# A change to a kernel

A Trainium2 kernel in Tile for eight cores. Each change is traced through the code before it is run; then its result is given, and at the end why.

## The inputs

From the reference program:

~~~python
kernel_name = 'mk_adaln_d1_jaxref_r4_b65933'
~~~

The reference program's inputs, by name, type and shape, before any split over the cores:

~~~text
L0_attn_x: bfloat16 [1, 2048, 512]
L0_attn_Wq: bfloat16 [512, 512]
L0_attn_Wk: bfloat16 [128, 512]
L0_attn_Wv: bfloat16 [128, 512]
L0_attn_Wo: bfloat16 [512, 512]
L0_ffn_router_w: bfloat16 [512, 64]
L0_ffn_router_bias: bfloat16 [64]
L0_ffn_wg: bfloat16 [64, 512, 128]
L0_ffn_wu: bfloat16 [64, 512, 128]
L0_ffn_wd: bfloat16 [64, 128, 512]
L0_ffn_swg: bfloat16 [2, 512, 512]
L0_ffn_swu: bfloat16 [2, 512, 512]
L0_ffn_swd: bfloat16 [2, 512, 512]
L0_c: bfloat16 [1, 512]
L0_wmod: bfloat16 [512, 3072]
~~~

## The kernel

This version passes the check below. Parts that the changes do not touch are left out, as marked.

~~~python
import contextlib
import numpy as np
import ml_dtypes
import concourse.bass as bass
import concourse.tile as tile
from concourse import mybir
from concourse.libnrt import PhysicalAddress, get_dma_mask_from_physical, logical_to_physical_core_id
BF = mybir.dt.bfloat16
F32 = mybir.dt.float32
F16 = mybir.dt.float16
I32 = mybir.dt.int32
ACT = mybir.ActivationFunctionType
OP = mybir.AluOpType
# ... lines 14 to 16 left out
W = 16
X = 8
NX = 8 * X
XU = X
WX = 4
# ... lines 22 to 25 left out
def _tables():
# ... lines 27 to 60 left out
    percore = np.concatenate(
        [msink.reshape(8, 128, 256), ones.reshape(8, 128, 256), keep, pw.reshape(8, 128, NX)],
        axis=2,
    ).astype(bf)
    iw = np.broadcast_to((BIG + np.arange(W))[:, None], (W, 64)).reshape(-1)
    ix = (WX * np.arange(X)[None, None, :] + np.arange(WX)[:, None, None] + 1 + np.zeros((1, 8, 1))).reshape(-1)
    half = np.broadcast_to(np.concatenate([iw, ix])[None], (128, 1024 + NX * WX)).astype(np.float16)
    e = np.arange(64)
    blk = ((e[:, None] // 8 == e[None, :] // 8) & (e[:, None] < e[None, :])).astype(np.float32)
    xc = np.where(np.arange(8)[None, :, None] == (e // 8)[:, None, None], np.arange(X)[None, None, :], -100).reshape(64, NX)
    thr = np.broadcast_to(W + WX * np.arange((128 - W) // WX)[None], (64, (128 - W) // WX))
# ... lines 72 to 74 left out
def kernel(tc, ins, outs):
# ... lines 76 to 87 left out
    NT = (128 - W) // WX
    with (
        tc.sbuf_pool(name="cst", bufs=1) as cst,
        tc.sbuf_pool(name="wrk", bufs=1) as wrk,
        tc.sbuf_pool(name="rot", bufs=2) as rot,
        tc.psum_pool(name="ps", bufs=1) as ps,
        contextlib.ExitStack() as scopes,
    ):
        att_scope = tc.sbuf_pool(name="att", bufs=1)
        att = att_scope.__enter__()
        def psA(name, dt=F32):
            n = 1024 if dt == F32 else 2048
            return ps.tile([128, n], dt, tag="A", bufs=2, name=name)
        def psB(name, dt=F32):
            n = 512 if dt == F32 else 1024
            return ps.tile([128, n], dt, tag="B", bufs=4, name=name)
        nc.scalar.preload_act_table_set("natural_log_exp_and_others")
        wkr = att.tile([128, 2, 512], BF, name="wkr")
        wqr = att.tile([128, 4, 512], BF, tag="wqr", name="wqr")
        wm = [att.tile([128, 4, 512], BF, name="wm%d" % j) for j in range(6)]
# ... lines 108 to 131 left out
        cco = cst.tile([128, 514 + NX], BF, name="cco")
# ... lines 133 to 138 left out
        wor = att.tile([128, 4, 512], BF, name="wor")
# ... lines 140 to 148 left out
        chf = cst.tile([128, 1024 + NX * WX], F16, name="chf")
# ... lines 150 to 152 left out
        ce = cst.tile([64, 64 + NX + NT + 1], F32, name="ce")
        nc.sync.dma_start(out=ce[:], in_=d_e64[:, :])
        blk = ce[:, 0:64]
        xc = ce[:, 64 : 64 + NX]
        thr = ce[:, 64 + NX : 64 + NX + NT]
        elc = ce[:, 64 + NX + NT :]
# ... lines 159 to 179 left out
        mx = [att.tile([128, 128], BF, name="mx%d" % q) for q in range(2)]
# ... lines 181 to 185 left out
        def fill(ap, n):
            for _ in range(n):
                nc.tensor.matmul(ap, lhsT=zero[:, 0:128], rhs=zero[:, 0 : ap.shape[-1]], start=True, stop=True)
        fill(warm[:, 0:512], 13)
# ... lines 190 to 199 left out
        nc.vector.tensor_tensor(out=sc[:], in0=cf[:], in1=rc[:], op=OP.mult)
        shl = wrk.tile([128, 4, 2], BF, name="shl")
        nc.vector.tensor_copy(shl[:, :, 0], sc[:])
        nc.vector.tensor_tensor(out=shl[:, :, 1], in0=sc[:], in1=shl[:, :, 0], op=OP.subtract)
        def mod_mm(pm, n, j, strided):
            for ch in range(4):
                cols = slice(ch, 512, 4) if strided else slice(ch * 128, ch * 128 + 128)
                for k in range(4):
                    nc.tensor.matmul(
                        pm[:, 8 * n + 2 * ch : 8 * n + 2 * ch + 2],
# ... lines 210 to 222 left out
        xn = att.tile([128, 5, 512], BF, name="xn")
        def ln1_stats(t):
            st = rot.tile([128, 6], F32, name="st1", bufs=4)
# ... lines 226 to 228 left out
        def ln1_rstd(a, b):
            lnv = rot.tile([128, 5], F32, name="lnv")
# ... lines 231 to 234 left out
        def ln1_norm_act(t):
            nc.vector.tensor_scalar(
                out=nb1[:, t : t + 1], in0=mv1[:, t, 0:1], scalar1=rs1[:, t : t + 1], scalar2=-1.0, op0=OP.mult, op1=OP.mult
            )
            nc.scalar.activation(xn[:, t, :], xt[:, t, :], ACT.Identity, scale=rs1[:, t : t + 1], bias=nb1[:, t : t + 1])
        def ln1_norm(t, eng):
            n = 32 if t == 4 else 128
            eng.tensor_scalar(
                out=xn[0:n, t, :], in0=xt[0:n, t, :], scalar1=mv1[0:n, t, 0:1], scalar2=rs1[0:n, t : t + 1],
                op0=OP.subtract, op1=OP.mult,
            )
        wqT = att.tile([128, 4, 512], BF, name="wqT")
        hT = att.tile([128, 4, 544], BF, name="hT")
        wkT = att.tile([128, 4, 2, 128], BF, name="wkT")
        def wk_transpose():
# ... lines 250 to 253 left out
            nc.scalar.activation(
                wkT[:].rearrange("p c h n -> p h c n"),
                pt[:].rearrange("p (h n) -> p h n", h=2)[:, :, 0:512].rearrange("p h (c n) -> p h c n", c=4),
                ACT.Copy,
            )
        ph = [psB("pt_h", BF) for c in range(4)]
# ... lines 260 to 272 left out
        fill(warm[:, 0:512], 3)
        h_transpose(2)
        h_transpose(3)
        fill(warm[:, 0:512], 6)
# ... lines 277 to 292 left out
        def wqT_copy(c):
            wo_ = wqT[:, c, :].rearrange("p (g v d) -> p g v d", g=4, v=4)
            wi_ = pwq[:, c * 512 : (c + 1) * 512].rearrange("p (v g d) -> p g v d", g=4, v=4)
            if c < 2:
                nc.scalar.activation(wo_, wi_, ACT.Copy)
            else:
                nc.vector.tensor_copy(wo_, wi_)
        ca = wrk.tile([128, 4], F32, name="ca")
        nc.vector.tensor_scalar(out=ca[:], in0=m1[:, 4:8], scalar1=1.0, scalar2=None, op0=OP.add)
        for c in range(4):
            if c % 2 == 0:
                nc.vector.tensor_scalar(
                    out=hT[:, c, :], in0=ph[c][:, 0:544], scalar1=ca[:, c : c + 1], scalar2=m1[:, c : c + 1], op0=OP.mult, op1=OP.add
                )
            else:
                nc.scalar.activation(hT[:, c, :], ph[c][:, 0:544], ACT.Identity, scale=ca[:, c : c + 1], bias=m1[:, c : c + 1])
        for c in (0, 2, 1, 3):
# ... lines 310 to 316 stand in the diff
        k0 = wrk.tile([128, 1], F32, name="k0")
        nc.vector.tensor_tensor(out=k0[:], in0=pk[:, 512:513], in1=cco[:, 513:514], op=OP.mult)
        nc.scalar.activation(kT[:, 256:512], pk[:, 256:512], ACT.Copy)
        keep = wrk.tile([128, 1], F32, name="keep")
        nc.gpsimd.tensor_copy(keep[:], cco[:, 512:513])
        for n0, n1 in ((0, 256), (512, 544)):
            nc.vector.tensor_scalar(out=kT[:, n0:n1], in0=pk[:, n0:n1], scalar1=keep[:], scalar2=k0[:], op0=OP.mult, op1=OP.add)
        qT = att.tile([128, 4, 256], BF, name="qT")
        for g2 in range(2):
            pq = psB("pq")
            for gg in range(2):
                g = 2 * g2 + gg
                for c in range(4):
                    nc.tensor.matmul(
                        pq[:, gg * 256 : (gg + 1) * 256],
                        lhsT=wqT[:, c, g * 128 : (g + 1) * 128],
                        rhs=hT[:, c, 256:512],
                        start=(c == 0),
                        stop=(c == 3),
                    )
            qo = qT[:, 2 * g2 : 2 * g2 + 2, :].rearrange("p g q -> p (g q)")
            if g2 == 0:
# ... lines 339 to 352 stand in the diff
        x1 = wrk.tile([128, 2, 512], F32, name="x1")
        def max_unit(qt, u, fill=True):
            k2, g = u // 4, u % 4
            pA = psA("pS")
            base = qt * 128
            def s_mm(c0, c1, k0, start, stop):
                for kk in range(2):
                    r = slice(32 * (2 * k2 + kk), 32 * (2 * k2 + kk) + 32)
                    nc.tensor.matmul(
                        pA[:, kk * 512 + c0 : kk * 512 + c1],
                        lhsT=qT[r, g, base : base + 128],
                        rhs=kT[r, k0 : k0 + c1 - c0],
# ... lines 365 to 367 left out
            if fill:
# ... lines 369 to 385 left out
        def max_end(qt, k2):
            pt = psB("pt_m", BF)
            r = slice(64 * k2, 64 * k2 + 64)
            nc.tensor.transpose(pt[r, 0:128], mx[qt][:, r], ident)
            nc.vector.scalar_tensor_tensor(
                out=R[qt][r, :].rearrange("p (g q) -> p g q", g=4),
# ... lines 392 to 395 left out
                op1=OP.mult,
            )
        def exp_unit(qt, u, wide):
# ... lines 399 to 404 left out
            else:
                os = [psB("pSTa")[:], psB("pSTb")[:]]
# ... lines 407 to 409 left out
            for kk in range(2):
                r = slice(32 * (2 * k2 + kk), 32 * (2 * k2 + kk) + 32)
                nc.tensor.matmul(os[kk], lhsT=onesL[r, var, :], rhs=R[qt][r, :], start=False, stop=True)
# ... lines 413 to 417 left out
            if kb != 1:
                sg_ = 1 if kb == 0 else -1
                po = pT[qt][:, kb, 2 * k2 : 2 * k2 + 2, :].rearrange("p a (g q) -> p (a g) q", g=4)
                nc.gpsimd.affine_select(
                    out=po, in_=po, pattern=[[0, 8], [-sg_, 128]], compare_op=OP.is_ge, fill=0.0, base=-1 if kb == 0 else 0,
                    channel_multiplier=sg_,
                )
        def sink_unit(qt):
            pB = psB("pSs")
# ... lines 427 to 431 left out
            for kv in range(4):
                r = slice(32 * kv, 32 * kv + 32)
                nc.tensor.matmul(pB[r, :], lhsT=onesL[r, 0, 0:32], rhs=R[qt][r, :], start=False, stop=False)
# ... lines 435 to 441 left out
        def yz_alloc(qt):
            YZ[qt] = (psB("pY"), psB("pZ"))
        def yz_unit(qt, kb, first, last):
# ... lines 445 to 451 left out
            for kv in range(4):
                r = slice(32 * kv, 32 * kv + 32)
                if kb < 3:
                    nc.tensor.matmul(pY[r, :], lhsT=V[:, qt + kb, r], rhs=pT[qt][:, kb, kv, :], start=first, stop=last)
                else:
                    nc.tensor.matmul(pY[r, :], lhsT=V[r, 4, 0:32], rhs=pTs[qt][r, :], start=first, stop=last)
        def att_out(qt):
            pY, pZ = YZ[qt]
            lz = rot.tile([128, 512], F32, name="lz", bufs=1)
            nc.scalar.activation(lz[:], pZ[:], ACT.Ln)
            rec = rot.tile([128, 512], F32, name="rec", bufs=1)
            nc.scalar.activation(rec[:], lz[:], ACT.Exp, scale=-1.0)
            yT = rot.tile([128, 4, 128], BF, name="yT")
            nc.vector.tensor_tensor(out=yT[:].rearrange("p g q -> p (g q)"), in0=pY[:], in1=rec[:], op=OP.mult)
            return yT
        def wo_transpose(g):
            pt = psB("pt_wo", BF)
            for t in range(4):
                nc.tensor.transpose(pt[:, t * 128 : (t + 1) * 128], wop[:, t, g, :], ident)
            nc.scalar.activation(woT[:, g, :], pt[:, 0:512], ACT.Copy)
        def mod_part(pm, n, j, strided, chs):
            for ch in chs:
                cols = slice(ch, 512, 4) if strided else slice(ch * 128, ch * 128 + 128)
                for k in range(4):
                    nc.tensor.matmul(
                        pm[:, 8 * n + 2 * ch : 8 * n + 2 * ch + 2],
                        lhsT=wm[j][:, k, cols],
                        rhs=shl[:, k, :],
                        start=(k == 0),
                        stop=(k == 3),
                    )
        max_unit(0, 0)
# ... lines 484 to 489 stand in the diff
        nc.gpsimd.tensor_scalar(out=sgn[:], in0=m2[:], scalar1=0.0, scalar2=-0.5, op0=OP.is_ge, op1=OP.add)
        ab = wrk.tile([128, 4], F32, name="ab")
        nc.gpsimd.tensor_tensor(out=ab[:], in0=m2[:], in1=sgn[:], op=OP.mult)
        nc.gpsimd.tensor_scalar(out=ab[:], in0=ab[:], scalar1=0.125, scalar2=4.0, op0=OP.max, op1=OP.mult)
        gab = wrk.tile([128, 4], F32, name="gab")
        nc.gpsimd.tensor_tensor(out=gab[:], in0=ab[:], in1=sgn[:], op=OP.mult)
        pv4 = psB("pv4")
        for c in range(4):
            for kv in range(4):
                r = slice(32 * kv, 32 * kv + 32)
                nc.tensor.matmul(pv4[r, 0:32], lhsT=hT[:, c, 512:544], rhs=wkT[:, c, 1, r], start=(c == 0), stop=(c == 3))
        nc.scalar.activation(V[:, 4, 0:32], pv4[:, 0:32], ACT.Copy)
        woT = wrk.tile([128, 4, 512], BF, tag="woT", name="woT")
        wop = att.tile([128, 4, 4, 128], BF, tag="wqr", name="wop")
        for t in range(4):
            nc.scalar.activation(
                wop[:, t, :, :].rearrange("p g (v d) -> p g v d", v=4),
                wor[:, t, :].rearrange("p (v g d) -> p g v d", v=4, g=4),
                ACT.Copy,
# ... lines 509 to 520 left out
        pgb = psB("pgb")
# ... lines 522 to 539 left out
        gbs = rot.tile([128, 512], F32, tag="rec", bufs=1, name="gbs")
        nc.vector.tensor_scalar(out=gbs[:], in0=pgb[:], scalar1=0.0, scalar2=-0.5, op0=OP.is_ge, op1=OP.add)
        nc.vector.tensor_tensor(out=gb[:], in0=pgb[:], in1=gbs[:], op=OP.mult)
# ... lines 543 to 545 left out
        nc.vector.scalar_tensor_tensor(out=gb[:], in0=gb[:], scalar=0.125, in1=gbs[:], op0=OP.max, op1=OP.mult)
        nc.gpsimd.tensor_scalar(out=gb[:], in0=gb[:], scalar1=4.0, scalar2=None, op0=OP.mult)
        pm3 = psB("pm3")
# ... lines 549 to 556 left out
        exp_unit(0, 5, False)
        mod_part(pm3, 1, 4, True, (2, 3))
        m3 = mod_sum(pm3, 2, "m3")
        sb_ = m3[:, 0:4]
        cb_ = wrk.tile([128, 4], F32, name="cb_")
        nc.vector.tensor_scalar(out=cb_[:], in0=m3[:, 4:8], scalar1=1.0, scalar2=None, op0=OP.add)
        sbh = wrk.tile([128, 4, 2], BF, name="sbh")
        nc.vector.tensor_copy(sbh[:, :, 0], sb_)
        nc.vector.tensor_tensor(out=sbh[:, :, 1], in0=sb_, in1=sbh[:, :, 0], op=OP.subtract)
        rwm = wrk.tile([128, 4, 64], F32, name="rwm")
        for k in range(4):
            nc.gpsimd.tensor_scalar(out=rwm[:, k, :], in0=rwf[:, k, :], scalar1=cb_[:, k : k + 1], scalar2=None, op0=OP.mult)
# ... lines 569 to 576 stand in the diff
        yz_unit(0, 0, True, False)
        max_unit(1, 6, False)
        exp_unit(1, 1, False)
        yz_unit(0, 1, False, False)
        yz_unit(0, 2, False, False)
        max_unit(1, 7, False)
        exp_unit(1, 2, False)
        yz_unit(0, 3, False, True)
        max_end(1, 1)
        psbw = psB("psbw")
        for k in range(4):
            for i in range(2):
# ... lines 589 to 594 left out
        def wd_scale(i, eng):
            eng.tensor_tensor(out=wd[:, i, :], in0=wd[:, i, :], in1=gb[:], op=OP.mult)
        mv2 = wrk.tile([128, 2, 2], F32, name="mv2")
        xn2 = wrk.tile([128, 2, 512], F32, tag="xn2", name="xn2")
        xn2b = wrk.tile([128, 2, 512], BF, name="xn2b")
        h2f = wrk.tile([128, 2, 512], F32, tag="h2f", name="h2f")
        h2b = wrk.tile([128, 4, 256], BF, name="h2b")
        lg = wrk.tile([128, 2, 64], F32, name="lg")
        t8 = wrk.tile([128, 2, 8], F32, name="t8")
        sel = wrk.tile([128, 2, 64], BF, name="sel")
        comb = wrk.tile([128, 2, 64], BF, name="comb")
        rk = wrk.tile([128, 2, 64], F16, name="rk")
        O = wrk.tile([128, 2, 1024], BF, tag="O", name="O")
        rkTb = wrk.tile([64, 2, 128], F32, name="rkTb")
        cnt = wrk.tile([64, 2], BF, name="cnt")
        cnta = wrk.tile([64, 8, 2], BF, name="cnta")
        def wo_x1(qt, yT):
            pO = psB("pO")
# ... lines 613 to 619 stand in the diff
            lnv = rot.tile([128, 1], F32, name="lnv2")
# ... lines 621 to 628 stand in the diff
            pt = psB("pt_h2")
            for c in range(4):
                nc.tensor.transpose(pt[:, c * 128 : (c + 1) * 128], xn2[:, h, c:512:4], identf[:])
            nc.scalar.activation(h2f[:, h, 0:256], pt[:, 0:256], ACT.Copy)
            nc.vector.tensor_copy(h2f[:, h, 256:512], pt[:, 256:512])
            for c in range(4):
                nc.gpsimd.tensor_scalar(
                    out=h2b[:, c, h * 128 : (h + 1) * 128], in0=h2f[:, h, c * 128 : (c + 1) * 128],
                    scalar1=cb_[:, c : c + 1], scalar2=sb_[:, c : c + 1], op0=OP.mult, op1=OP.add,
                )
        nms = {}
        def router_a(h):
            pl = psB("pl")
            for c in range(4):
                nc.tensor.matmul(pl[:, 0:64], lhsT=h2f[:, h, c * 128 : (c + 1) * 128], rhs=rwm[:, c, :], start=(c == 0), stop=(c == 3))
            nc.vector.tensor_tensor(out=lg[:, h, :], in0=pl[:, 0:64], in1=sbw[:], op=OP.add)
            lb = rot.tile([128, 64], F32, name="lb")
            nc.vector.tensor_tensor(out=lb[:], in0=lg[:, h, :], in1=rbias[:], op=OP.add)
            nc.vector.max(t8[:, h, :], lb[:])
            nm = rot.tile([128, 1], F32, name="nm")
            nms[h] = nm
            nc.vector.tensor_scalar(out=sel[:, h, :], in0=lb[:], scalar1=t8[:, h, 3:4], scalar2=None, op0=OP.is_ge)
            nc.vector.tensor_reduce(out=nm[:], in_=lg[:, h, :], axis=AX.X, op=OP.max, negate=True)
        def router_b(h):
            prk = psB("prk")
            nc.tensor.matmul(prk[:, 0:64], lhsT=upper, rhs=sel[:, h, :], start=True, stop=True)
            nc.tensor.matmul(prk[0:64, 64:192], lhsT=sel[:, h, :], rhs=upper, start=True, stop=True)
            nc.tensor.matmul(prk[0:64, 192:193], lhsT=sel[:, h, :], rhs=ones32[:, 0:1], start=True, stop=True)
            nc.vector.tensor_copy(rk[:, h, :], prk[:, 0:64])
            nc.vector.tensor_tensor(
                out=O[:, h, :].rearrange("p (w e) -> p w e", w=W),
                in0=rk[:, h, None, :].to_broadcast([128, W, 64]),
                in1=iota_w.rearrange("p (w e) -> p w e", w=W),
                op=OP.is_equal,
            )
            nc.vector.tensor_copy(rkTb[:, h, :], prk[0:64, 64:192])
            nc.vector.tensor_copy(cnt[:, h : h + 1], prk[0:64, 192:193])
        def weights(h):
            nm = nms[h]
            ee = rot.tile([128, 64], F32, name="ee")
            nc.scalar.activation(ee[:], lg[:, h, :], ACT.Exp, bias=nm[:])
            ew = rot.tile([128, 64], F32, name="ew")
            ss = rot.tile([128, 1], F32, name="ss")
            nc.vector.scalar_tensor_tensor(
                out=ew[:], in0=ee[:], scalar=1.0, in1=sel[:, h, :], op0=OP.mult, op1=OP.mult, accum_out=ss[:]
            )
# ... lines 675 to 682 stand in the diff
        yT0 = att_out(0)
        exp_unit(1, 4, True)
        exp_unit(1, 5, True)
        sink_unit(1)
        wo_x1(0, yT0)
        yz_alloc(1)
        yz_unit(1, 0, True, False)
# ... lines 690 to 696 stand in the diff
        moe = scopes.enter_context(tc.sbuf_pool(name="moe", bufs=1, reuse_waits="tile"))
        XR = [moe.tile([128, 8, 2, 4, W * 4], BF, name="XR%d" % i) for i in range(2)]
        XRx = moe.tile([128, 8, 2, 4, WX * X], BF, name="XRx")
        XS = [moe.tile([128, 8, 2, 4, W * 4], BF, tag="XS%d" % i, name="XS%d" % i) for i in range(2)]
        XSx = moe.tile([128, 8, 2, 4, WX * X], BF, tag="XSx", name="XSx")
        YR = [moe.tile([128, 8, 512], BF, name="YR%d" % i) for i in range(2)]
        YRx = moe.tile([128, X // 2, 512], BF, name="YRx")
        out_scope = tc.collective(
            replica_groups=GROUPS, shared_outs=[XR[0][:], XR[1][:], XRx[:], cnta[:]], sems=6
        )
        cc = out_scope.__enter__()
        def xchg(slot, dst, src, **kw):
            inc = cc.remote_dma_broadcast_einops(dst, src, remote_sem=cc.sems[slot], **kw)
            cc.wait_inc(cc.sems[slot], inc, acquire=[dst])
        asT = wrk.tile([128, 8, 256], BF, name="asT")
        sh0 = [psA("psh0"), psA("psh1")]
        def shared0_mm(s, jj):
            for t, wt in enumerate((swg, swu)):
                for ch in range(4):
                    nc.tensor.matmul(
                        sh0[s][:, t * 512 + jj * 128 : t * 512 + (jj + 1) * 128], lhsT=wt[:, s, ch, jj * 128 : (jj + 1) * 128],
# ... lines 718 to 724 stand in the diff
                in1=sg[:].rearrange("p (j n) -> p j n", j=4), op=OP.mult,
            )
        def shared_up(h, j):
            s, jj = j // 4, j % 4
            t = slice(h * 128, h * 128 + 128)
            pg = psB("psh")
            for ch in range(4):
                nc.tensor.matmul(
                    pg[:, 0:128], lhsT=swg[:, s, ch, jj * 128 : (jj + 1) * 128], rhs=h2b[:, ch, t], start=(ch == 0), stop=(ch == 3)
                )
            for ch in range(4):
                nc.tensor.matmul(
                    pg[:, 128:256], lhsT=swu[:, s, ch, jj * 128 : (jj + 1) * 128], rhs=h2b[:, ch, t], start=(ch == 0), stop=(ch == 3)
                )
            sg = rot.tile([128, 128], BF, name="sgs", bufs=3)
            nc.scalar.activation(sg[:], pg[:, 0:128], ACT.Silu)
            nc.vector.tensor_tensor(out=asT[:, j, t], in0=pg[:, 128:256], in1=sg[:], op=OP.mult)
        def evac_mod(dst, src, ch, act):
            if act:
                nc.scalar.activation(dst, src, ACT.Identity, scale=cb_[:, ch : ch + 1], bias=sb_[:, ch : ch + 1])
            else:
                nc.vector.tensor_scalar(
                    out=dst, in0=src, scalar1=cb_[:, ch : ch + 1], scalar2=sb_[:, ch : ch + 1], op0=OP.mult, op1=OP.add
                )
        def dispatch(half, h):
            Ov = O[:, h, :].rearrange("p (w c e) -> p w c e", w=W, c=8)[:, :, :, 4 * half : 4 * half + 4]
            for ch in range(4):
                pd = psB("pd")
                nc.tensor.matmul(pd[:], lhsT=xn2b[:, h, ch:512:4], rhs=Ov, start=True, stop=True)
                evac_mod(
                    XS[half][:, :, h, ch, :].rearrange("p c (w e) -> p w c e", w=W),
                    pd[:].rearrange("p (w c e) -> p w c e", w=W, c=8),
                    ch,
                    ch < 3 if h == 0 else ch % 2 == 0,
                )
        def send(half, h):
            xchg(
                2 * h + half,
                XR[half][:, :, h].rearrange("p r c n -> p r (c n)"),
                XS[half][:, :, h].rearrange("p r c n -> p r (c n)"),
# ... lines 765 to 796 stand in the diff
        OwX = moe.tile([128, 2, X // 2, 128], BF, name="OwX")
        nc.gpsimd.memset(OwX[:], 0.0)
        def spread(h):
            nc.gpsimd.tensor_tensor(
                out=Ow[:, h, :, :].rearrange("p e (c w) -> p w c e", c=8),
                in0=O[:, h, :].rearrange("p (w c e) -> p w c e", w=W, c=8),
                in1=comb[:, h, None, :].to_broadcast([128, W, 64]).rearrange("p w (c e) -> p w c e", c=8),
                op=OP.mult,
            )
        spread(0)
        pc = psB("pt_c", BF)
        for h in range(2):
# ... lines 809 to 811 left out
        def expert_up(u):
            if u < 8:
                half, e4, e = u // 4, u % 4, u
                xv = XR[half][:].rearrange("p r h c (w e) -> p c e (r h) w", e=4)
                pg = psB("pge")
                for ch in range(4):
                    nc.tensor.matmul(pg[:, 0:256], lhsT=wgu[:, e, 0, ch * 128 : (ch + 1) * 128], rhs=xv[:, ch, e4], start=(ch == 0), stop=(ch == 3))
                for ch in range(4):
                    nc.tensor.matmul(pg[:, 256:512], lhsT=wgu[:, e, 1, ch * 128 : (ch + 1) * 128], rhs=xv[:, ch, e4], start=(ch == 0), stop=(ch == 3))
                sg = rot.tile([128, 256], BF, name="sge", bufs=3)
                nc.scalar.activation(sg[:], pg[:, 0:256], ACT.Silu)
                ae = rot.tile([128, 2, 8 * W], BF, name="ae", bufs=3)
                nc.vector.tensor_tensor(
                    out=ae[:].rearrange("p h (r w) -> p r h w", r=8),
                    in0=pg[:, 256:512].rearrange("p (r h w) -> p r h w", r=8, h=2),
                    in1=sg[:].rearrange("p (r h w) -> p r h w", r=8, h=2),
                    op=OP.mult,
                )
                acts[u] = (ae, None)
            else:
                pg = psB("pgx")
                n = 16 * WX
                for q in range(2):
                    xx = 2 * (u - 8) + q
                    xv = XRx[:].rearrange("p r h c (w e) -> p c e (r h) w", e=X)
                    for t in range(2):
                        o = pg[:, (2 * t + q) * n : (2 * t + q + 1) * n]
                        for ch in range(4):
                            c0 = t * 512 + ch * 128
                            nc.tensor.matmul(o, lhsT=gw[xx // 2][:, xx % 2, c0 : c0 + 128], rhs=xv[:, ch, xx], start=(ch == 0), stop=(ch == 3))
                sg = rot.tile([128, 2 * n], BF, name="sgx", bufs=3)
                nc.scalar.activation(sg[:], pg[:, 0 : 2 * n], ACT.Silu)
                ax = rot.tile([128, 2 * n], BF, name="ax", bufs=3)
                nc.vector.tensor_tensor(out=ax[:], in0=pg[:, 2 * n : 4 * n], in1=sg[:], op=OP.mult)
                acts[u] = (ax, None)
# ... lines 847 to 854 left out
        pX = psB("pX0")
# ... lines 856 to 859 left out
        nc.vector.tensor_scalar(
            out=x0[:, 2:3], in0=x0[:, 0:1], scalar1=float(WX), scalar2=float(1 - W - BIG), op0=OP.mult, op1=OP.add
# ... lines 862 to 864 left out
        Sa = wrk.tile([64, NX], F32, name="Sa")
        nc.vector.tensor_scalar(out=Sa[:], in0=xc, scalar1=x0[:, 0:1], scalar2=None, op0=OP.is_ge)
        S = wrk.tile([64, NX], F16, name="S")
        nc.vector.scalar_tensor_tensor(out=S[:], in0=xc, scalar=x0[:, 1:2], in1=Sa[:], op0=OP.is_lt, op1=OP.mult)
        rkT = wrk.tile([64, 256], F16, name="rkT")
        nc.vector.tensor_scalar(out=rkT[:], in0=rkTb[:].rearrange("p h t -> p (h t)"), scalar1=x0[:, 2:3], scalar2=None, op0=OP.add)
        expert_up(0)
        shared0_act(0)
        Ox = wrk.tile([128, 2, NX * WX], BF, name="Ox")
        R2 = wrk.tile([128, 2, NX], F16, name="R2")
        Wx = wrk.tile([128, 2, NX], BF, name="Wx")
        elw = wrk.tile([1, NX], F32, name="elw")
        elp = wrk.tile([1, 1], F32, name="elp")
        eli = wrk.tile([1, 1], I32, name="eli")
        pr2 = psB("pr2")
        for h in range(2):
            nc.tensor.matmul(pr2[:, h * NX : (h + 1) * NX], lhsT=rkT[:, h * 128 : (h + 1) * 128], rhs=S[:], start=True, stop=True)
        for h in range(2):
            nc.tensor.matmul(pr2[:, (2 + h) * NX : (3 + h) * NX], lhsT=combT[:, h * 128 : (h + 1) * 128], rhs=S[:], start=True, stop=True)
        nc.tensor.matmul(pr2[0:1, 4 * NX : 5 * NX], lhsT=elh[:], rhs=S[:], start=True, stop=True)
        nc.tensor.matmul(pr2[0:1, 5 * NX : 5 * NX + 1], lhsT=ovf[:], rhs=one64[:], start=True, stop=True)
        nc.vector.tensor_copy(R2[:].rearrange("p h n -> p (h n)"), pr2[:, 0 : 2 * NX])
        for h in range(2):
            nc.vector.tensor_tensor(
                out=Ox[:, h, :].rearrange("p (w n) -> p w n", w=WX),
                in0=R2[:, h, None, :].to_broadcast([128, WX, NX]),
                in1=iota_x.rearrange("p (w n) -> p w n", w=WX),
                op=OP.is_equal,
            )
        nc.vector.tensor_copy(Wx[:].rearrange("p h n -> p (h n)"), pr2[:, 2 * NX : 4 * NX])
        nc.vector.scalar_tensor_tensor(
            out=elw[:], in0=pr2[0:1, 4 * NX : 5 * NX], scalar=1.0, in1=cco[0:1, 514:], op0=OP.mult, op1=OP.mult, accum_out=elp[:]
        )
        nc.vector.tensor_copy(eli[:], elp[:])
        flg = wrk.tile([1, 1], I32, name="flg")
# ... lines 900 to 905 stand in the diff
        left = wrk.tile([64, 256], BF, name="left")
        fcl = wrk.tile([128, 2, 64], F32, name="fcl")
        with tc.If(flag > 0):
            nc.vector.scalar_tensor_tensor(
                out=left[:], in0=rkTb[:].rearrange("p h t -> p (h t)"), scalar=BIG + W - 0.5, in1=combT[:], op0=OP.is_ge, op1=OP.mult
            )
            nc.vector.scalar_tensor_tensor(
                out=left[:], in0=rkT[:], scalar=XU * WX + 0.5, in1=left[:], op0=OP.is_ge, op1=OP.mult
            )
            pl_ = psB("pt_left", BF)
            for h in range(2):
                nc.tensor.transpose(pl_[:, h * 64 : (h + 1) * 64], left[:, h * 128 : (h + 1) * 128], ident[0:64, 0:64])
            nc.vector.tensor_copy(fcl[:].rearrange("p h e -> p (h e)"), pl_[:, 0:128])
            nc.vector.memset(fF[:], 0.0)
            with tc.For_i(0, 64, 1) as ie:
                fg = fw[:, 0:512].rearrange("p (k f) -> p k f", k=4)
                fu = fw[:, 512:1024].rearrange("p (k f) -> p k f", k=4)
                fd = fw[:, 1024:1536]
                nc.sync.dma_start(out=fg, in_=ins["L0_ffn_wg"][bass.ds(ie, 1), :, :].rearrange("e (p k) f -> p (e k) f", k=4))
                nc.sync.dma_start(out=fu, in_=ins["L0_ffn_wu"][bass.ds(ie, 1), :, :].rearrange("e (p k) f -> p (e k) f", k=4))
                nc.sync.dma_start(out=fd, in_=ins["L0_ffn_wd"][bass.ds(ie, 1), :, :].rearrange("e f d -> f (e d)"))
                pg = psB("pgf")
                for t, wt in enumerate((fg, fu)):
                    for ch in range(4):
# ... lines 930 to 939 stand in the diff
                    nc.vector.scalar_tensor_tensor(
                        out=fF[:, h, :], in0=pyf[:], scalar=fcl[:, h, bass.ds(ie, 1)], in1=fF[:, h, :], op0=OP.mult, op1=OP.add
                    )
# ... lines 943 to 959 stand in the diff
            for q in range(2):
                ov = OwX[:, h, :, :].rearrange("p x (q c t w) -> p q w c x t", q=2, c=8, t=2)[:, q, :, :, :, h]
                nc.gpsimd.tensor_tensor(
                    out=ov,
                    in0=Ox[:, h, :].rearrange("p (w c x q) -> p q w c x", w=WX, c=8, q=2)[:, q],
                    in1=Wx[:, h, None, :].to_broadcast([128, WX, NX]).rearrange("p w (c x q) -> p q w c x", c=8, q=2)[:, q],
                    op=OP.mult,
                )
        gw = [wrk.tile([128, 2, 1024], BF, tag=t, name="gw_" + t) for t in ("woT", "xn2", "h2f", "O")]
        gd = [wrk.tile([128, 5, 512], BF, tag="xt", name="gd0"), moe.tile([128, 4, 512], BF, tag="XSx", name="gd1")]
        wordv = nc.vector.value_load(eli[0:1, 0:1], min_val=0, max_val=8**X - 1)
# ... lines 971 to 979 left out
        def pt_b(h):
            pt = psB("pt_o", BF)
            for e in range(8):
                nc.tensor.transpose(pt[:, e * 128 : (e + 1) * 128], Ow[:, h, e, :], ident)
            nc.scalar.activation(PT[:, h, :, :].rearrange("p e t -> p (e t)"), pt[:], ACT.Copy)
        def pt_c(h):
            ptx = psB("pt_ox", BF)
            for xx in range(X // 2):
                nc.tensor.transpose(ptx[:, xx * 128 : (xx + 1) * 128], OwX[:, h, xx, :], ident)
            nc.scalar.activation(PTx[:, h, :, :].rearrange("p e t -> p (e t)"), ptx[:, 0 : X // 2 * 128], ACT.Copy)
# ... lines 990 to 1000 left out
        def expert_down(u):
            a, ev = acts.pop(u)
            py = psA("py")
            if u < 8:
                half, e4 = u // 4, u % 4
                for h in range(2):
                    nc.tensor.matmul(py[:, h * 512 : (h + 1) * 512], lhsT=a[:, h, :], rhs=wd[:, u, :], start=True, stop=True)
                nc.scalar.activation(YS[half][:, e4, :], py[:, 0:512], ACT.Copy)
                nc.vector.tensor_copy(YS[half][:, 4 + e4, :], py[:, 512:1024])
            else:
                n = 16 * WX
                for q in range(2):
                    nc.tensor.matmul(
                        py[0:n, q * 512 : (q + 1) * 512], lhsT=a[:, q * n : (q + 1) * n], rhs=gd[(2 * (u - 8) + q) // 4][:, (2 * (u - 8) + q) % 4, :], start=True, stop=True
                    )
# ... lines 1016 to 1033 stand in the diff
            if u < X - 3:
                granule_weights(u)
            if u == 2:
                pt_b(0)
            if u == 4:
                pt_b(1)
            if u == 5:
                pt_c(0)
            if u == 6:
                pt_c(1)
            if u == 3:
                xchg(0, YR[0][:], YS[0][:], rearrange=back)
            if u == 7:
# ... lines 1047 to 1054 stand in the diff
                d = slice(c * 256, (c + 1) * 256)
                pf = psB("pf")
                for e in range(8):
                    nc.tensor.matmul(pf[:, 0:256], lhsT=PT[:, h, e, :], rhs=YR[e // 4][:, h * 4 + e % 4, d], start=(e == 0), stop=False)
                for xx in range(X // 2):
                    nc.tensor.matmul(pf[:, 0:256], lhsT=PTx[:, h, xx, :], rhs=YRx[:, xx, d], start=False, stop=(xx == X // 2 - 1))
                nc.vector.tensor_tensor(out=fin[:, h, d], in0=pf[:, 0:256], in1=xs[:, h, d], op=OP.add)
        for arm in tc.SwitchCoreId([mybir.EngineType.Pool]):
            rank = arm.logical % 8
            first = arm.logical - rank
            phys = [logical_to_physical_core_id(first + r, arm.node_id_4, trn_type="TRN2") for r in range(8)]
            root = PhysicalAddress.from_phys(phys[0])
# ... lines 1067 to 1081 left out
~~~

## The check

Each version is built for the chip and then run in the instruction-level simulator with its race detector on. The run must end, and the outputs must be finite and agree with the reference within bounds. A version can fail by a data race, a semaphore race, a deadlock, NaN or inf, wrong values, a read of memory that it has not written, or a refusal by the build. The simulator fills memory that was never written with NaN and refuses most reads of bytes that still belong to an earlier tile. Tile gives a tile its slot at its first write; tiles of one tag take their slots in the order in which the code first writes them, while other ready work may be reordered; a deadlock over slots is found when the kernel is built. The race detector takes semaphore waits and drains, with what follows from them, as order. Queue order serves between TensorE's matmuls and transposes, except in the row-tile case below; on another engine it does not order a compute instruction's write after an earlier compute instruction's read, whatever the distance. It also counts as data races, when nothing orders them, two engines on one PSUM bank and 32-partition quadrant, reads included; two matmuls from different row tiles of one tiling mode into one bank and quadrant; and two Pool instructions in which different Q7 cores both read or both write the same 16 partitions, the cores being counted from each operand's start partition. A wait on an engine's compute instruction covers its earlier compute instructions. Most reads of SBUF or PSUM bytes last written under another tensor's name are refused, padding included.

## Change 1, to the kernel above

~~~diff
--- before.py
+++ after.py
@@ -310,7 +310,7 @@
             wqT_copy(c)
         kT = att.tile([128, 544], BF, name="kT")
         pk = psA("pk")
-        fill(pk[:, 0:512], 4)
+        fill(pk[:, 0:512], 1)
         for n0, n1 in ((0, 512), (512, 544)):
             for c in range(4):
                 nc.tensor.matmul(pk[:, n0:n1], lhsT=wkT[:, c, 0, :], rhs=hT[:, c, n0:n1], start=(c == 0), stop=(c == 3))
@@ -339,14 +339,6 @@
                 nc.vector.tensor_scalar(out=qo, in0=pq[:], scalar1=float(1.0 / np.sqrt(32.0)), scalar2=None, op0=OP.mult)
             else:
                 nc.scalar.activation(qo, pq[:], ACT.Copy, scale=float(1.0 / np.sqrt(32.0)))
-        V = att.tile([128, 5, 128], BF, name="V")
-        pv = psB("pv")
-        for t in range(4):
-            for c in range(4):
-                nc.tensor.matmul(
-                    pv[:, t * 128 : (t + 1) * 128], lhsT=hT[:, c, t * 128 : (t + 1) * 128], rhs=wkT[:, c, 1, :], start=(c == 0), stop=(c == 3)
-                )
-        nc.scalar.activation(V[:, 0:4, :].rearrange("p t n -> p (t n)"), pv[:], ACT.Copy)
         R = [att.tile([128, 512], BF, name="R%d" % q) for q in range(2)]
         pT = [att.tile([128, 3, 4, 512], BF, name="pT%d" % q) for q in range(2)]
         pTs = [att.tile([128, 512], BF, name="pTs%d" % q) for q in range(2)]
@@ -484,6 +476,14 @@
         pm2 = psB("pm2")
         mod_part(pm2, 0, 2, False, (0, 1))
         max_unit(0, 1)
+        V = att.tile([128, 5, 128], BF, name="V")
+        pv = psB("pv")
+        for t in range(4):
+            for c in range(4):
+                nc.tensor.matmul(
+                    pv[:, t * 128 : (t + 1) * 128], lhsT=hT[:, c, t * 128 : (t + 1) * 128], rhs=wkT[:, c, 1, :], start=(c == 0), stop=(c == 3)
+                )
+        nc.scalar.activation(V[:, 0:4, :].rearrange("p t n -> p (t n)"), pv[:], ACT.Copy)
         mod_part(pm2, 0, 2, False, (2, 3))
         m2 = mod_sum(pm2, 1, "m2")
         sgn = wrk.tile([128, 4], F32, name="sgn")
@@ -569,8 +569,8 @@
         sink_unit(0)
         max_unit(1, 4)
         max_end(1, 0)
-        wo_transpose(0)
-        wo_transpose(1)
+        for g in range(4):
+            wo_transpose(g)
         max_unit(1, 5)
         exp_unit(1, 0, False)
         yz_alloc(0)
@@ -613,7 +613,8 @@
             for g in range(4):
                 nc.tensor.matmul(pO[:], lhsT=yT[:, g, :], rhs=woT[:, g, :], start=(g == 0), stop=(g == 3))
             nc.vector.tensor_tensor(out=x1[:, qt, :], in0=pO[:], in1=xt[:, 2 + qt, :], op=OP.add)
-        def ln2(h):
+        rss = {}
+        def ln2_a(h):
             st = rot.tile([128, 6], F32, name="st2")
             nc.vector.bn_stats(st[:], x1[:, h, :])
             nc.vector.bn_aggr(mv2[:, h, :], st[:])
@@ -621,8 +622,10 @@
             nc.scalar.activation(lnv[:], mv2[:, h, 1:2], ACT.Ln, bias=eps[:])
             rs = rot.tile([128, 1], F32, name="rs2")
             nc.scalar.activation(rs[:], lnv[:], ACT.Exp, scale=-0.5)
+            rss[h] = rs
+        def ln2_b(h):
             nc.vector.tensor_scalar(
-                out=xn2[:, h, :], in0=x1[:, h, :], scalar1=mv2[:, h, 0:1], scalar2=rs[:], op0=OP.subtract, op1=OP.mult
+                out=xn2[:, h, :], in0=x1[:, h, :], scalar1=mv2[:, h, 0:1], scalar2=rss[h][:], op0=OP.subtract, op1=OP.mult
             )
             (nc.gpsimd if h == 0 else nc.vector).tensor_copy(xn2b[:, h, :], xn2[:, h, :])
         def h2_transpose(h):
@@ -675,8 +678,6 @@
             rr = rot.tile([128, 1], F32, name="rr")
             nc.vector.reciprocal(rr[:], ss[:])
             nc.vector.tensor_scalar(out=comb[:, h, :], in0=ew[:], scalar1=rr[:], scalar2=None, op0=OP.mult)
-        wo_transpose(2)
-        wo_transpose(3)
         exp_unit(1, 3, True)
         for i in range(5):
             wd_scale(i, nc.vector)
@@ -690,7 +691,8 @@
         yz_unit(1, 1, False, False)
         yz_unit(1, 3, False, False)
         yz_unit(1, 2, False, True)
-        ln2(0)
+        ln2_a(0)
+        ln2_b(0)
         yT1 = att_out(1)
         h2_transpose(0)
         att_scope.__exit__(None, None, None)
@@ -718,7 +720,7 @@
                         rhs=h2b[:, ch, 0:128], start=(ch == 0), stop=(ch == 3),
                     )
         def shared0_act(s):
-            sg = rot.tile([128, 512], BF, name="sgs0", bufs=1)
+            sg = rot.tile([128, 512], BF, tag="sgs0", name="sgs0", bufs=1)
             nc.scalar.activation(sg[:], sh0[s][:, 0:512], ACT.Silu)
             nc.vector.tensor_tensor(
                 out=asT[:, 4 * s : 4 * s + 4, 0:128], in0=sh0[s][:, 512:1024].rearrange("p (j n) -> p j n", j=4),
@@ -765,32 +767,33 @@
                 rearrange="R p S f -> S p R f",
             )
         wo_x1(1, yT1)
+        ln2_a(1)
         router_a(0)
-        ln2(1)
+        ln2_b(1)
+        router_b(0)
         shared0_mm(0, 0)
-        router_b(0)
         shared0_mm(0, 1)
-        shared0_mm(0, 2)
         h2_transpose(1)
+        router_a(1)
         dispatch(0, 0)
         send(0, 0)
         for i in range(5, 8):
             wd_scale(i, nc.gpsimd)
-        router_a(1)
         dispatch(1, 0)
         router_b(1)
         send(1, 0)
         xchg(4, cnta[:], cnt[:], repeat="R p f -> S p R f")
+        shared0_mm(0, 2)
+        shared0_mm(0, 3)
+        dispatch(0, 1)
+        send(0, 1)
+        dispatch(1, 1)
+        send(1, 1)
         weights(0)
         weights(1)
         nc.scalar.preload_act_table_set("silu_and_others")
         for jj in range(4):
             shared0_mm(1, jj)
-        shared0_mm(0, 3)
-        dispatch(0, 1)
-        send(0, 1)
-        dispatch(1, 1)
-        send(1, 1)
         PT = moe.tile([128, 2, 8, 128], BF, name="PT")
         PTx = moe.tile([128, 2, X // 2, 128], BF, name="PTx")
         Ow = moe.tile([128, 2, 8, 128], BF, name="Ow")
@@ -900,6 +903,18 @@
         nc.vector.tensor_copy(flg[:], pr2[0:1, 5 * NX : 5 * NX + 1])
         expert_up(1)
         shared0_act(1)
+        expert_up(2)
+        for h in range(2):
+            for ch in range(4):
+                pd = psB("pdx")
+                nc.tensor.matmul(pd[:, 0 : NX * WX], lhsT=xn2b[:, h, ch:512:4], rhs=Ox[:, h, :], start=True, stop=True)
+                evac_mod(
+                    XSx[:, :, h, ch, :].rearrange("p c (w e) -> p w c e", w=WX),
+                    pd[:, 0 : NX * WX].rearrange("p (w c e) -> p w c e", w=WX, c=8),
+                    ch,
+                    ch % 2 == 0,
+                )
+        xchg(5, XRx[:].rearrange("p r h c n -> p r (h c n)"), XSx[:].rearrange("p r h c n -> p r (h c n)"), rearrange="R p S f -> S p R f")
         flag = nc.values_load(flg[0:1, 0:1], min_val=0, max_val=64)
         fw = wrk.tile([128, 2048], BF, tag="woT", name="fw")
         fF = wrk.tile([128, 2, 512], F32, tag="xn2", name="fF")
@@ -930,10 +945,10 @@
                         nc.tensor.matmul(
                             pg[:, t * 256 : (t + 1) * 256], lhsT=wt[:, ch, :], rhs=h2b[:, ch, :], start=(ch == 0), stop=(ch == 3)
                         )
-                sg = rot.tile([128, 256], BF, name="sge", bufs=3)
-                nc.scalar.activation(sg[:], pg[:, 0:256], ACT.Silu)
-                af = rot.tile([128, 2, 8 * W], BF, name="ae", bufs=3)
-                nc.vector.tensor_tensor(out=af[:].rearrange("p h n -> p (h n)"), in0=pg[:, 256:512], in1=sg[:], op=OP.mult)
+                sg = rot.tile([128, 512], BF, tag="sgs0", bufs=1, name="sgf")
+                nc.scalar.activation(sg[:, 0:256], pg[:, 0:256], ACT.Silu)
+                af = rot.tile([128, 2, 8 * W], BF, name="af", bufs=1)
+                nc.vector.tensor_tensor(out=af[:].rearrange("p h n -> p (h n)"), in0=pg[:, 256:512], in1=sg[:, 0:256], op=OP.mult)
                 for h in range(2):
                     pyf = psB("pyf")
                     nc.tensor.matmul(pyf[:], lhsT=af[:, h, :], rhs=fd, start=True, stop=True)
@@ -943,17 +958,6 @@
             for h in range(2):
                 nc.vector.tensor_tensor(out=fF[:, h, :], in0=fF[:, h, :], in1=gb[:], op=OP.mult)
                 nc.vector.tensor_tensor(out=x1[:, h, :], in0=x1[:, h, :], in1=fF[:, h, :], op=OP.add)
-        for h in range(2):
-            for ch in range(4):
-                pd = psB("pdx")
-                nc.tensor.matmul(pd[:, 0 : NX * WX], lhsT=xn2b[:, h, ch:512:4], rhs=Ox[:, h, :], start=True, stop=True)
-                evac_mod(
-                    XSx[:, :, h, ch, :].rearrange("p c (w e) -> p w c e", w=WX),
-                    pd[:, 0 : NX * WX].rearrange("p (w c e) -> p w c e", w=WX, c=8),
-                    ch,
-                    ch % 2 == 0,
-                )
-        xchg(5, XRx[:].rearrange("p r h c n -> p r (h c n)"), XSx[:].rearrange("p r h c n -> p r (h c n)"), rearrange="R p S f -> S p R f")
         spread(1)
         out_scope.__exit__(None, None, None)
         for h in range(2):
@@ -1016,18 +1020,23 @@
                 nc.scalar.activation(YSx[:, 0, u - 8, :], py[0:n, 0:512], ACT.Copy)
                 nc.vector.tensor_copy(YSx[:, 1, u - 8, :], py[0:n, 512:1024])
         xs = wrk.tile([128, 2, 512], F32, name="xs")
-        def shared_down(h):
-            pO = psB("pshd")
+        pshd = {}
+        def shared_down_a(h):
+            pO = pshd[h] = psB("pshd")
             for j in range(8):
                 nc.tensor.matmul(pO[:], lhsT=asT[:, j, h * 128 : (h + 1) * 128], rhs=swd[:, j, :], start=(j == 0), stop=(j == 7))
+        def shared_down_b(h):
+            pO = pshd[h]
             tmp = rot.tile([128, 512], F32, name="shtmp", bufs=1)
             nc.vector.tensor_tensor(out=tmp[:], in0=pO[:], in1=gb[:], op=OP.mult)
             nc.vector.tensor_tensor(out=xs[:, h, :], in0=tmp[:], in1=x1[:, h, :], op=OP.add)
         back = "R (S w) x d -> S (R w) x d"
         NU = 8 + X // 2
         for u in range(NU):
-            if u + 2 < NU:
+            if 2 < u + 2 < NU:
                 expert_up(u + 2)
+            if u == NU - 1:
+                shared_down_a(0)
             expert_down(u)
             if u < 6:
                 shared_up(1, 2 + u)
@@ -1047,8 +1056,9 @@
                 xchg(1, YR[1][:], YS[1][:], rearrange=back)
         for q in range(2):
             xchg(2, YRx[64 * q : 64 * q + 64], YSx[:, q], rearrange=back)
-        for h in range(2):
-            shared_down(h)
+        shared_down_a(1)
+        shared_down_b(0)
+        shared_down_b(1)
         fin = wrk.tile([128, 2, 512], BF, name="fin")
         for h in range(2):
             for c in range(2):
~~~

### Trace

1. The diff, in order.
- `fill(pk[:, 0:512], 4)` becomes 1: zero matmuls into bank 0 of `pk` (tag A).
- `V` and `pv` (tag B) move from before `R` to after `max_unit(0, 1)`.
- `wo_transpose(2)` and `(3)` move up beside 0 and 1: `pt_wo` (tag B), `woT`.
- `ln2` splits into `ln2_a` and `ln2_b`, passing `rs` through `rss`.
- `shared0_act` gets the explicit tag `sgs0`.
- The router, dispatch, send, weights and `shared0_mm` calls are reordered.
- `expert_up(2)` and the `pdx`/`XSx`/`xchg(5, ...)` block move ahead of `flag`.
- Inside the If, `sg` takes tag `sgs0` and `af` gets its own name with `bufs=1`.
- `shared_down` splits; half a of h = 0 runs at u = NU-1.

2. Fill count. Does anything rely on four fills? The fill uses `start=True, stop=True` with `zero`, and the real groups follow with `start=(c == 0)` over columns 0..511 and 512..543. The first real matmul overwrites those columns. Columns 544 and up of `pk` are not read in the printed lines. The fill only keeps the PE busy.

3. `V`. Who reads it between the old and new places? In the printed lines the first reader is `yz_unit(0, 0, True, False)`, and the write into `V[:, 4, 0:32]` comes from `pv4`, which still follows. Parts of `max_unit` are left out; its printed matmul takes `qT` and `kT`. The operands `hT` and `wkT` must still hold their data at the new place: `pv4` reads both even later, so neither is reused before. Slices: `yz_unit` reads `V[:, qt + kb, r]` with qt + kb at most 1 + 2 = 3, written by the activation over 0:4, and `V[r, 4, 0:32]` from `pv4`.

4. Tag B around it: four slots of one bank. `pm2` is first written by the `(0, 1)` mod part, then `pv`, then `pm2` again for `(2, 3)`. `pv` is released by its activation and needs nothing from `pm2`, so two slots are held at most. Groups in `pm2` each close with k == 3 before the next opens, and `pv` is in another bank, so no `first_mm` clears an open group.

5. `wo_transpose`. It reads `wop[:, t, g, :]`, written for all t right after `woT` is declared, well above. At the new point `yz_alloc(0)` has not run, so `pY` and `pZ` hold nothing, and four `pt_wo` tiles rotate through B with an ACT copy freeing each. `woT[:, 2:4]` is read first in `wo_x1(0, yT0)`, later. This closes.

6. `ln2`. `ln2_a(0)`, `ln2_b(0)` run back to back. For h = 1, `ln2_a(1)` follows `wo_x1(1, yT1)`, which writes `x1[:, 1]`; `router_a(0)` comes between, then `ln2_b(1)` reads `rss[1]`. `rs2` rotates over two slots with two tiles in all. `xn2[:, 1]` is written before `h2_transpose(1)`.

7. Router order by hand: router_a(0), ln2_b(1), router_b(0), shared0_mm(0,0), (0,1), h2_transpose(1), router_a(1), dispatch(0,0), send, dispatch(1,0), router_b(1), send(1,0), cnta, shared0_mm(0,2), (0,3), dispatch(0,1), send, dispatch(1,1), send, weights.
- `router_a(1)` needs `h2f[:, 1]`, from `h2_transpose(1)` just before.
- `dispatch(·, 0)` needs `O[:, 0]`, from `router_b(0)`; `dispatch(·, 1)` needs `O[:, 1]`, from `router_b(1)`.
- `xchg(4, ...)` still follows both `cnt` columns.
- `weights(h)` reads `nms[h]`: two `nm` tiles, two slots, both still alive. It reads `sel` and `lg`, written earlier. `comb` is first read by `spread(0)`, after.
- Slots `2 * h + half` stay 0, 1, 2, 3 whatever the order, so each semaphore gets the same increments.

8. Activation tables. `weights` uses Exp and now follows Identity evacuations; the silu preload still comes after `weights(1)`. Every Ln and Exp of `ln2_a` is before it.

9. Tag A. `sh0[0]` is first written by shared0_mm(0,0), `sh0[1]` by shared0_mm(1,0): two slots, both held until `shared0_act(0)` and `(1)`. Does another tag A tile come between? `py` first appears in `expert_down(0)`, after `shared0_act(1)`. All of jj = 0..3 for s = 0 precede `shared0_act(0)`.

10. `expert_up(2)` early. Its `ae` takes the third of three slots, held until `expert_down(2)`. Would the If now wait for ever for an `ae`? The old `af` was named `ae`, and would have. The new one is `rot.tile([128, 2, 8 * W], BF, name="af", bufs=1)`, a tag of its own, and `sgf` takes `sgs0`, whose last holder, `shared0_act(1)`, has its DVE reader above the If. Both tiles fit: 512 columns, of which 0:256 are written and read. New bytes: 2*128*2 = 512 per partition; the total cannot be formed.

11. Loop trips: u = 0 gives `2 < 2`, false, so no second `expert_up(2)`; then `expert_down(0)` frees a slot. u = 1 runs `expert_up(3)`; u = 9 runs `expert_up(11)`; u = 10 gives 12 < 12, false. All of 0..11 run once. `expert_up(2)` reads `XR[0]`, as experts 0 and 1 do, and `wgu[:, 2]`, whose load is in lines left out.

12. `pdx` and `xchg(5)` early. `Ox[:, h, :]` is written before, from `R2`; `xn2b` for both h is written; `cb_` and `sb_` are old. `XRx` belongs to `shared_outs`, and the send lies inside the scope, before `out_scope.__exit__`. Slot 5 has one use in it. Could the If overwrite what is sent? `fw` takes tag `woT`, `fF` takes `xn2`; neither is `XSx` or `xn2b`. `gd1` with tag `XSx` is still allocated after the send, so its fill waits for the DMA's read. Exchanges for `XR[1]` could already be outstanding over the If, so one more adds no new kind of wait; a peer's arrival no longer depends on its own branch.

13. `shared_down_a(0)` at u = 11. Is `asT[:, 0:8, 0:128]` complete? `shared0_act(0)` and `(1)` wrote j = 0..3 and 4..7. For h = 1, `shared_up(1, 2 + u)` ends at j = 7 with u = 5; j = 0, 1 are in lines left out, whose place did not move. `pshd[0]` holds one B slot over `expert_down(11)`, which uses tag A. Then `pshd[1]` takes a second, both are freed by the b halves, and `pf` follows. `x1` and `gb` are read after the If, as needed.

14. Engine rules: the moved instructions keep their engines, so no Pool operand reaches PSUM, and the new `sg[:, 0:256]` matches `pg[:, 0:256]`. Tag B and A tiles own whole banks, so Tile's bank tracking covers ACT against DVE.

15. Weighing. No fault follows from the printed lines. The riskiest access is the If's use of rotating buffers with three `ae` tiles held; it is closed by `name="af", bufs=1` and tag `sgs0`. The residue is 512 bytes of space and unseen loads. The forecast is a pass.

Verdict before the run: it passes the check (chance of passing: 88 in 100).

### Result

The version passed the check.

## Why change 1 passed

A near version deadlocked:

~~~text
concourse.bass_interp.DeadlockException: Deadlock detected!
Tile ae_1483 (needed by I-1449, BassTileConditionalBlock from kernel.py::923) is waiting for a slot of tag 'ae' (without tag= or offset=, a tile's tag is its name) of pool 'rot' (bufs=3); all of that tag's slots are held by ae_1350, ae_1387, ae_1403.
If the tiles on a line above must be live at the same time, raise bufs= for their tag or give some of them another tag.
Core 0, ins I-1495, InstTensorTensor from kernel.py::803 deadlocked waiting for instruction I-1449, BassTileConditionalBlock from kernel.py::923 to start in instruction I-1495
[cut]
~~~

From that version to this one:

~~~diff
--- before.py
+++ after.py
@@ -721,5 +721,5 @@
                     )
         def shared0_act(s):
-            sg = rot.tile([128, 512], BF, name="sgs0", bufs=1)
+            sg = rot.tile([128, 512], BF, tag="sgs0", name="sgs0", bufs=1)
             nc.scalar.activation(sg[:], sh0[s][:, 0:512], ACT.Silu)
             nc.vector.tensor_tensor(
@@ -946,8 +946,8 @@
                             pg[:, t * 256 : (t + 1) * 256], lhsT=wt[:, ch, :], rhs=h2b[:, ch, :], start=(ch == 0), stop=(ch == 3)
                         )
-                sg = rot.tile([128, 256], BF, name="sge", bufs=3)
-                nc.scalar.activation(sg[:], pg[:, 0:256], ACT.Silu)
-                af = rot.tile([128, 2, 8 * W], BF, name="ae", bufs=3)
-                nc.vector.tensor_tensor(out=af[:].rearrange("p h n -> p (h n)"), in0=pg[:, 256:512], in1=sg[:], op=OP.mult)
+                sg = rot.tile([128, 512], BF, tag="sgs0", bufs=1, name="sgf")
+                nc.scalar.activation(sg[:, 0:256], pg[:, 0:256], ACT.Silu)
+                af = rot.tile([128, 2, 8 * W], BF, name="af", bufs=1)
+                nc.vector.tensor_tensor(out=af[:].rearrange("p h n -> p (h n)"), in0=pg[:, 256:512], in1=sg[:, 0:256], op=OP.mult)
                 for h in range(2):
                     pyf = psB("pyf")
~~~

The easiest place to break was the runtime branch. Adding `expert_up(2)` before `with tc.If(flag > 0):` puts a third `ae` tile in a tag with `bufs=3`. Each is read last in `expert_down(u)`, through `acts.pop(u)`, and every `expert_down` stands after the branch. Tile schedules an If as one unit, so a tile allocated inside needs its slot before the block can start.

In the near version the branch's tile was `name="ae", bufs=3`, with no `tag=`, so it was a fourth tile of that tag. The message says so: `ae_1483`, needed by the conditional block I-1449, waits while `ae_1350`, `ae_1387` and `ae_1403` hold all slots, likely those of `expert_up(0)`, `(1)` and `(2)`. The InstTensorTensor I-1495 waits for that block to start.

Here `name="af", bufs=1` gives the branch a tag of its own. Its `sg` moves to tag `sgs0`, whose last earlier user, `shared0_act(1)`, finishes reading before the branch; the message names only `ae`. In the kernel before the change only two `ae` tiles were held there, so the third slot served. The rule is in the message, and the counts are in the code.

The loop guard `2 < u + 2 < NU` keeps unit 2 from being issued twice.

On a chip. No chip run of this version is shown, and a pass in the simulator leaves that open.

The trace in hindsight. Step 10 decided it: it counted `ae` as three of three slots held until `expert_down`, foresaw that the old name would wait for ever, and closed that with `name="af", bufs=1`. Recounted, 2*128*2 is 512 bytes; units 0, 1 and 2 run before the loop, and u = 1 to 9 issues 3 to 11. 

The pass settles the space doubt left in steps 10 and 15. It also settles, for the check, the doubts that rested on left-out lines: `wgu[:, 2]` in step 11, the rest of `max_unit` in step 3, and j = 0, 1 of `asT` in step 13.

To carry over. When a producer is moved ahead of a runtime If, count the tiles of each rotating tag that stay held across the block, add those the block allocates, and compare with `bufs`; a tile without `tag=` shares by its name.
